# A change to a kernel

A Trainium2 kernel in Tile for eight cores. Each change is traced through the code before it is run; then its result is given, and at the end why.

## The inputs

From the reference program:

~~~python
kernel_name = 'mk_decoder_postln_d1_seqx_r8_066f24'
~~~

The reference program's inputs, by name, type and shape, before any split over the cores:

~~~text
x: bfloat16 [4, 256, 256]
ctx_512: bfloat16 [4, 256, 64]
L0_attn_w_qkv: bfloat16 [768, 256]
L0_attn_b_qkv: bfloat16 [768]
L0_attn_w_out: bfloat16 [256, 256]
L0_attn_b_out: bfloat16 [256]
L0_xattn_W0: bfloat16 [8, 64, 32]
L0_xattn_a_self0: bfloat16 [8, 32]
L0_xattn_a_neigh0: bfloat16 [8, 32]
L0_xattn_b0: bfloat16 [8, 32]
L0_xattn_W1: bfloat16 [8, 256, 32]
L0_xattn_a_self1: bfloat16 [8, 32]
L0_xattn_a_neigh1: bfloat16 [8, 32]
L0_xattn_b1: bfloat16 [8, 32]
L0_ffn_gate_w: bfloat16 [16, 256]
L0_ffn_expert_gate_w: bfloat16 [16, 176, 256]
L0_ffn_expert_up_w: bfloat16 [16, 176, 256]
L0_ffn_expert_down_w: bfloat16 [16, 256, 176]
L0_ffn_shared_gate_w: bfloat16 [704, 256]
L0_ffn_shared_up_w: bfloat16 [704, 256]
L0_ffn_shared_down_w: bfloat16 [256, 704]
L0_ffn_shared_expert_gate_w: bfloat16 [1, 256]
~~~

## The kernel

This version passes the check below. Parts that the changes do not touch are left out, as marked.

~~~python
import numpy as np, ml_dtypes
from concourse import mybir, bass
from concourse.libnrt import PhysicalAddress, logical_to_physical_core_id, get_dma_mask_from_physical
BF = mybir.dt.bfloat16
F32 = mybir.dt.float32
ALU = mybir.AluOpType
ACT = mybir.ActivationFunctionType
AX = mybir.AxisListType
NEG = -1.0e30
def input_shard_spec():
    b = ("core_a", "core_b")
    c = ("core_a", "core_b", "hbm")
# ... lines 13 to 22 left out
def dest(arm, r):
    lg = arm.logical - arm.logical % 8 + r
    ph = logical_to_physical_core_id(lg, arm.node_id_4, trn_type="TRN2")
    pa = PhysicalAddress.from_phys(ph, node_id=arm.node_id_4)
    return pa, get_dma_mask_from_physical(arm.pa.phys, ph)
def tables():
    bf = ml_dtypes.bfloat16
    ident = np.eye(128, dtype=np.float32)
    P = np.arange(128)
# ... lines 32 to 34 left out
    cs = lambda pos: (np.cos(pos[:, None] * freq[None]), np.sin(pos[:, None] * freq[None]))
# ... lines 36 to 38 left out
    ctf = np.concatenate([c0, c1, s0, s1] + dg + [e8], 1).astype(np.float32)
    pt, pf = [], []
    for p in range(2):
        rows = np.concatenate([64 * p + np.arange(64), 128 + 64 * p + np.arange(64)])
# ... lines 43 to 48 left out
def kernel(tc, ins, outs):
    nc = tc.nc
    V, S, P, T, SP = nc.vector, nc.scalar, nc.gpsimd, nc.tensor, nc.sync
    out = outs[0]
    g = lambda n: ins[n]
    ct_np, cf_np, pt_np, pf_np = tables()
    ctab_d = nc.inline_tensor(ct_np, name="ctab_d")
    ctf_d = nc.inline_tensor(cf_np, name="ctf_d")
# ... lines 57 to 69 stand in the diff
        every2 = sb.tile([128, 8, 1024], BF, name="every2")
        h0T = sb.tile([128, 256], BF, name="h0T")
        pair = sb.tile([128, 2, 256], BF, name="pair")
        res = sb.tile([128, 256], BF, name="res")
        every = sb.tile([128, 8, 256], BF, name="every")
        psp = SP.partition_id()
        pv = V.partition_id()
        pvec = V.snap(pv % 2)
        xb = sb.tile([128, 2, 256], BF, name="xb")
        SP.dma_start(out=xb[:], in_=g("x")[0].rearrange("(t p) d -> p t d", p=128))
        ctab = sb.tile([128, 136], BF, name="ctab")
        S.dma_start(out=ctab[:], in_=ctab_d[:, :])
# ... lines 82 to 84 left out
        S.activation(out=dum[:, 0:1], in_=pexp[:], func=ACT.Exp)
        ctf = sb.tile([128, 67], F32, name="ctf")
        S.dma_start(out=ctf[:], in_=ctf_d[:, :])
        wqkv = sb.tile([128, 6, 256], BF, name="wqkv")
        wq_v = g("L0_attn_w_qkv").rearrange("(t p) d -> p t d", p=128)
        SP.dma_start(out=wqkv[:, 2:6, :], in_=wq_v[:, 2:6, :])
        bq = sb.tile([1, 768], BF, name="bq")
        S.dma_start(out=bq[:], in_=g("L0_attn_b_qkv").rearrange("(t f) -> t f", t=1))
# ... lines 93 to 100 stand in the diff
        ptab = sb.tile([128, 384], BF, name="ptab")
        ptf = sb.tile([128, 2, 16], F32, name="ptf")
        SP.dma_start(out=ptf[:].rearrange("p t j -> p (t j)"), in_=ptf_d[bass.ds(psp % 2, 1), :, :].rearrange("a p f -> (a p) f"))
        SP.dma_start(out=ptab[:], in_=ptab_d[bass.ds(psp % 2, 1), :, :].rearrange("a p f -> (a p) f"))
        rows = sb.tile([1, 4, 256], BF, name="rows")
        wg = sb.tile([110, 2, 4, 256], BF, name="wg")
        for i, (ne, ns) in enumerate((("L0_ffn_expert_gate_w", "L0_ffn_shared_gate_w"), ("L0_ffn_expert_up_w", "L0_ffn_shared_up_w"))):
            ev = g(ne).rearrange("e f h -> (e f) h")
            SP.dma_start(out=wg[:, i, 0:3, :], in_=ev[0:330, :].rearrange("(c p) h -> p c h", p=110))
            SP.dma_start(out=wg[0:22, i, 3, :], in_=ev[330:352, :])
            SP.dma_start(out=wg[22:110, i, 3, :], in_=g(ns)[:, :])
        dn = sb.tile([128, 2, 440], BF, name="dn")
        for e in range(2):
            SP.dma_start(out=dn[:, :, e * 176:(e + 1) * 176], in_=g("L0_ffn_expert_down_w")[e].rearrange("(c p) f -> p c f", p=128))
        SP.dma_start(out=dn[:, :, 352:440], in_=g("L0_ffn_shared_down_w").rearrange("(c p) f -> p c f", p=128))
# ... lines 116 to 122 stand in the diff
            SP.dma_start(out=W1[:, c, :, :], in_=g("L0_xattn_W1")[:, c * 128:(c + 1) * 128, :].rearrange("h p o -> p h o"))
        ab1 = sb.tile([128, 2, 256], BF, name="ab1")
        SP.dma_start(out=ab1[:, 0, :], in_=g("L0_xattn_a_self1").rearrange("(t h) o -> t (h o)", t=1).to_broadcast([128, 256]))
        SP.dma_start(out=ab1[:, 1, :], in_=g("L0_xattn_a_neigh1").rearrange("(t h) o -> t (h o)", t=1).to_broadcast([128, 256]))
        gw = sb.tile([17, 256], BF, name="gw")
        SP.dma_start(out=gw[0:16, :], in_=g("L0_ffn_gate_w")[:, :])
        SP.dma_start(out=gw[16:17, :], in_=g("L0_ffn_shared_expert_gate_w")[:, :])
        ident = ctab[:, 0:128]
        dcol = ctab[:, 128:136]
        cosK = ctf[:, 0:32].rearrange("p (c j) -> p c j", c=2)
        sinK = ctf[:, 32:64].rearrange("p (c j) -> p c j", c=2)
        mask_q = ptab[:, 0:256]
        maskT0, maskT1 = ptab[:, 256:320], ptab[:, 320:384]
        def st(shape, dt, name):
            return sb.tile(shape, dt, name=name)
        ones = st([1, 256], BF, "ones")
        scr = st([128, 512], BF, "scr")
        identf = st([128, 128], F32, "identf")
        Ka = st([128, 2, 16, 32], BF, "Ka")
        Qa = st([128, 16, 32], BF, "Qa")
        Va = st([128, 2, 16, 17], BF, "Va")
        PT0 = st([128, 4, 2, 2, 128], BF, "PT0")
        PT1 = st([128, 4, 2, 2, 128], BF, "PT1")
        xT = st([128, 2, 256], BF, "xT")
        xTo = st([128, 2, 2, 64], BF, "xTo")
        wkvT = st([128, 2, 512], BF, "wkvT")
        wqT = st([128, 2, 256], BF, "wqT")
        woT = st([128, 2, 256], BF, "woT")
        KT = st([128, 4, 256], BF, "KT")
        QT = st([128, 4, 128], BF, "QT")
# ... lines 153 to 159 stand in the diff
        pr0 = st([64, 2, 8, 32], F32, "pr0")
        pr1 = st([128, 2, 2, 8, 32], F32, "pr1")
        wtp = [st([(64, 128)[l], l + 1, 4, 32], BF, f"wtp{l}") for l in range(2)]
        wsp = [st([(64, 128)[l], l + 1, 2, 4, 32], BF, f"wsp{l}") for l in range(2)]
        Lt = [st([128, 2, 128], BF, f"Lt{l}") for l in range(2)]
        Rt = [st([128, 256], BF, f"Rt{l}") for l in range(2)]
        R2 = st([128, 256], BF, "R2")
        e0 = st([128, 4, 2, 256], F32, "e0")
        fh = [st([128, 2, 8, 33], BF, f"fh{l}") for l in range(2)]
        fl = [st([128, 2, 8, 32], BF, f"fl{l}") for l in range(2)]
        gwT = st([128, 2, 17], BF, "gwT")
        ctSf = ctS[:].rearrange("f p c r -> f (p c r)")
        Qaf = Qa[:].rearrange("p h j -> p (h j)")
        Qa4 = Qa[:].rearrange("p (t i) j -> p t i j", t=4)
        MM = dict(skip_group_check=True)
        with tc.collective(replica_groups=[list(range(8))], shared_outs=[every1[:], every2[:], pair[:], every[:]], sems=4) as cc, \
                tc.manual_schedule(engines={mybir.EngineType.PE, mybir.EngineType.DVE, mybir.EngineType.Activation, mybir.EngineType.Pool}):
            V.memset(scr[:], 0.25)
            V.memset(ones[:], 1.0)
            V.memset(every[:], 0.0)
            P.memset(Ka[:, :, :, 16:32], 0.0)
# ... lines 181 to 274 stand in the diff
                    for b in range(2):
                        r0 = 32 * (i0 + b)
# ... lines 277 to 290 stand in the diff
                    T.matmul(c0[:, b, :, 0:64], lhsT=ident, rhs=maskT0.unsqueeze(1).to_broadcast([128, 2, 64]), start=True, stop=False, **MM)
                    T.matmul(c1[:, b], lhsT=ident, rhs=maskT1.unsqueeze(1).to_broadcast([128, 2, 64]), start=False, stop=False, **MM)
                for tt in range(2):
                    t = t0 + tt
                    for b in range(2):
                        r0 = 32 * (i0 + b)
                        T.matmul(c0[:, b, tt, :], lhsT=KT[r0:r0 + 32, t, 0:128], rhs=QT2[r0:r0 + 32, t, :], start=False, stop=True, tile_position=(r0, 0), **MM)
                    for b in range(2):
                        r0 = 32 * (i0 + b)
                        T.matmul(c1[:, b, tt, :], lhsT=KT[r0:r0 + 32, t, 128:256], rhs=QT2[r0:r0 + 32, t, 64:128], start=False, stop=True, tile_position=(r0, 0), **MM)
                S.activation(out=PT0[:, q], in_=c0, func=ACT.Exp, scale=0.25)
                S.activation(out=PT1[:, q, :, :, 64:128], in_=c1, func=ACT.Exp, scale=0.25)
            def pvmm(q):
                t0, i0 = 2 * (q // 2), 2 * (q % 2)
                for b in range(2):
                    for tt in range(2):
# ... lines 307 to 383 stand in the diff
            pvmm(3)
            rd = st([128, 16], F32, "rd")
# ... lines 386 to 392 stand in the diff
            oT = st([128, 2, 128], BF, "oT")
# ... lines 394 to 401 stand in the diff
                    stt = st([128, 1, 6], F32, "st" + nm)
                    V.bn_stats(out=stt[:, 0, :], in_=src)
                V.bn_aggr(out=mv[:], in_=stt[:])
                ve = st([128, 1], F32, "ve" + nm)
                V.tensor_scalar(out=ve[:], in0=mv[:, 1:2], scalar1=1e-5, scalar2=k, op0=ALU.add, op1=ALU.mult)
                rs = st([128, 1], F32, "rstd" + nm)
                P.tensor_tensor(out=rs[:], in0=ve[:], in1=pexp[:], op=ALU.pow)
                return mv, rs
# ... lines 410 to 416 stand in the diff
            rs1 = st([128, 1], F32, "rs1")
            nb1 = st([128, 1], F32, "nb1")
# ... lines 419 to 424 stand in the diff
            h1 = st([128, 256], F32, "h1")
            st2 = st([128, 2, 6], F32, "st2")
# ... lines 427 to 449 stand in the diff
                    V.reciprocal(out=rd[:], in_=hp[:, :, 32])
                    num, rdb = hp[:, :, 0:32], rd[:].unsqueeze(2).to_broadcast([128, 4, 32])
                    mn = wk.tile([128, 4, 32], F32, name="mn", tag="mn")
                    V.scalar_tensor_tensor(out=mn[:], in0=num, scalar=0.0, in1=rdb, op0=ALU.min, op1=ALU.mult)
                    ee = wk.tile([128, 4, 32], F32, name="ee", tag="ee")
                    S.activation(out=ee[:], in_=mn[:], func=ACT.Exp)
                    hx = wk.tile([128, 4, 32], F32, name="hx", tag="hx")
                    V.tensor_tensor(out=hx[:], in0=num, in1=rdb, op=ALU.mult)
                    cs = slice(k * 128, (k + 1) * 128)
# ... lines 459 to 467 stand in the diff
                        if k == 1:
                            S.activation(out=dum[:, 1:2], in_=ee[:, 0, 0:1], func=ACT.Silu)
            def fin(z, mx, act):
                zs = wk.tile([128, 2, 256], BF, name="zs", tag="zs")
                if act:
                    nm = wk.tile([128, 1], F32, name="nm", tag="nm")
                    V.tensor_scalar(out=nm[:], in0=mx[:, 1:2], scalar1=-1.0, scalar2=None, op0=ALU.mult)
                    S.activation(out=zs[:, 1, :], in_=z[:, 1, :], func=ACT.Identity, bias=nm[:, 0:1], scale=1.0)
                for j in range(2 - act):
                    V.tensor_scalar(out=zs[:, j, :], in0=z[:, j, :], scalar1=mx[:, j:j + 1], scalar2=None, op0=ALU.subtract)
                return zs
            def zp0(i):
                z = wk.tile([128, 2, 256], BF, name="z", tag="z")
                mx = wk.tile([128, 2], F32, name="mx", tag="mx")
                for j in range(2):
                    V.tensor_tensor_reduce(out=z[:, j, :], in0=e0[:, i, j, :], in1=Ab[:], scale=1.0, scalar=-3e38, op0=ALU.add, op1=ALU.max, accum_out=mx[:, j:j + 1])
                return fin(z, mx, 1 if i in (1, 2) else 0)
            g0 = Gat(0, zp0)
# ... lines 486 to 503 stand in the diff
                ms = [e for e in range(16) if mask >> e & 1]
                pm, sm = sum(1 << e for e in ms[:8]), sum(1 << e for e in ms[8:16])
                paS, _ = dest(arm, me)
# ... lines 507 to 524 stand in the diff
                ps = Wt[i]
                w0 = 32 * ((i + 1) % 4)
                for j in range(2):
                    T.matmul(ps[:, 0, j, :], lhsT=Lt[1][32 * i:32 * i + 32, j, :], rhs=Rt[1][32 * i:32 * i + 32, :], start=(j == 0), stop=True, tile_position=(32 * i, 0), **MM)
                    T.matmul(ps[:, 1, j, :], lhsT=dcol[w0:w0 + 32, 2 * i + j:2 * i + j + 1].to_broadcast([32, 128]), rhs=R2[w0:w0 + 32, :], start=False, stop=True, tile_position=(w0, 0), **MM)
                r = wk.tile([128, 2, 256], F32, name="r", tag="r")
                S.activation(out=r[:], in_=ps[:, 0], func=ACT.Relu, scale=0.8)
                z = wk.tile([128, 2, 256], BF, name="z", tag="z")
                mx = wk.tile([128, 2], F32, name="mx", tag="mx")
# ... lines 534 to 575 stand in the diff
                sls[r] = sl = wk.tile([128, 440], F32, name="sl", tag="sl")
                S.activation(out=sl[:], in_=gus[r][:, 0, 0:440], func=ACT.Silu)
            def Gh(r):
                hids[r] = hid = wk.tile([128, 440], BF, name="hid", tag="hid")
# ... lines 580 to 586 stand in the diff
                S.copy(out=hT[0:110], in_=hps[0:110])
# ... lines 588 to 606 stand in the diff
            V.tensor_scalar(out=dd[:], in0=lp[:, 0:16], scalar1=m8[:, 0:1], scalar2=None, op0=ALU.subtract)
            th = st([128, 17], F32, "th")
# ... lines 609 to 618 stand in the diff
            V.reciprocal(out=den[:], in_=den[:])
            V.scalar_tensor_tensor(out=den[:], in0=th[:, 0:16], scalar=1.0, in1=den[:], op0=ALU.add, op1=ALU.mult)
# ... lines 621 to 629 stand in the diff
            for r in range(8):
                Hh(r)
                if r + 2 < 8:
                    G(r + 2)
# ... lines 634 to 636 left out
                    Gh(r + 2)
            mv, rs = ln_stats(y2[:], "3")
            V.tensor_scalar(out=res[:], in0=y2[:], scalar1=mv[:, 0:1], scalar2=rs[:, 0:1], op0=ALU.subtract, op1=ALU.mult)
            for arm in tc.SwitchCoreId([mybir.EngineType.Pool]):
# ... lines 641 to 652 stand in the diff
~~~

## The check

Each version is built for the chip and then run in the instruction-level simulator with its race detector on. The run must end, and the outputs must be finite and agree with the reference within bounds. A version can fail by a data race, a semaphore race, a deadlock, NaN or inf, wrong values, a read of memory that it has not written, or a refusal by the build. The simulator fills memory that was never written with NaN and refuses most reads of bytes that still belong to an earlier tile. Tile gives a tile its slot at its first write; tiles of one tag take their slots in the order in which the code first writes them, while other ready work may be reordered; a deadlock over slots is found when the kernel is built. The race detector takes semaphore waits and drains, with what follows from them, as order. Queue order serves between TensorE's matmuls and transposes, except in the row-tile case below; on another engine it does not order a compute instruction's write after an earlier compute instruction's read, whatever the distance. It also counts as data races, when nothing orders them, two engines on one PSUM bank and 32-partition quadrant, reads included; two matmuls from different row tiles of one tiling mode into one bank and quadrant; and two Pool instructions in which different Q7 cores both read or both write the same 16 partitions, the cores being counted from each operand's start partition. A wait on an engine's compute instruction covers its earlier compute instructions. Most reads of SBUF or PSUM bytes last written under another tensor's name are refused, padding included.

## Change 1, to the kernel above

~~~diff
--- before.py
+++ after.py
@@ -57,13 +57,11 @@
     ptab_d = nc.inline_tensor(pt_np, name="ptab_d")
     ptf_d = nc.inline_tensor(pf_np, name="ptf_d")
     with tc.sbuf_pool(name="sb", bufs=1) as sb, tc.sbuf_pool(name="wk", bufs=3) as wk, \
-            tc.psum_pool(name="pb", bufs=2) as pb, tc.psum_pool(name="ps", bufs=2) as psd, tc.psum_pool(name="po", bufs=1) as po:
-        def big(dt=F32, shape=(128, 1024)):
-            return pb.tile(list(shape), dt, name="big", tag="big")
-        def om(tag, dt=F32, shape=(128, 512)):
-            return po.tile(list(shape), dt, name="om" + tag, tag=tag)
-        def sd(dt=F32, shape=(128, 512)):
-            return psd.tile(list(shape), dt, name="sd", tag="sd")
+            tc.psum_pool(name="pp", bufs=1) as pp:
+        cnt = [0]
+        def pt(bank, shape, dt=F32):
+            cnt[0] += 1
+            return pp.tile(list(shape), dt, name=f"p{cnt[0]}b{bank}", offset=2048 * bank)
         mine1 = sb.tile([128, 1760], BF, name="mine1")
         every1 = sb.tile([128, 8, 1760], BF, name="every1")
         mine2 = sb.tile([128, 1024], BF, name="mine2")
@@ -93,8 +91,9 @@
         SP.dma_start(out=wqkv[:, 0:2, :], in_=wq_v[:, 0:2, :])
         ctxb = sb.tile([128, 2, 64], BF, name="ctxb")
         S.dma_start(out=ctxb[:], in_=g("ctx_512")[0].rearrange("(t p) d -> p t d", p=128))
-        W0 = sb.tile([64, 8, 32], BF, name="W0")
-        P.dma_start(out=W0[:], in_=g("L0_xattn_W0").rearrange("h f o -> f h o"))
+        W0 = sb.tile([65, 8, 32], BF, name="W0")
+        P.dma_start(out=W0[0:64], in_=g("L0_xattn_W0").rearrange("h f o -> f h o"))
+        S.dma_start(out=W0[64:65], in_=g("L0_xattn_b0").rearrange("(t h) o -> t h o", t=1))
         ab0 = sb.tile([64, 2, 256], BF, name="ab0")
         P.dma_start(out=ab0[:, 0, :], in_=g("L0_xattn_a_self0").rearrange("(t h) o -> t (h o)", t=1).to_broadcast([64, 256]))
         P.dma_start(out=ab0[:, 1, :], in_=g("L0_xattn_a_neigh0").rearrange("(t h) o -> t (h o)", t=1).to_broadcast([64, 256]))
@@ -116,7 +115,6 @@
         wout = sb.tile([128, 2, 256], BF, name="wout")
         SP.dma_start(out=wout[:], in_=g("L0_attn_w_out").rearrange("(t p) d -> p t d", p=128))
         SP.dma_start(out=rows[:, 1, :], in_=g("L0_attn_b_out").rearrange("(t f) -> t f", t=1))
-        SP.dma_start(out=rows[:, 2, :], in_=g("L0_xattn_b0").rearrange("(t h) o -> t (h o)", t=1))
         SP.dma_start(out=rows[:, 3, :], in_=g("L0_xattn_b1").rearrange("(t h) o -> t (h o)", t=1))
         W1 = sb.tile([128, 2, 8, 32], BF, name="W1")
         for c in range(2):
@@ -153,7 +151,7 @@
         QT2 = st([128, 4, 128], BF, "QT2")
         kt = [st([128, 2, 16, 8, 2], F32, f"kt{i}") for i in range(2)]
         qt = [st([128, 16, 8, 2], F32, f"qt{i}") for i in range(2)]
-        ctS = st([64, 2, 2, 64], BF, "ctS")
+        ctS = st([65, 2, 2, 64], BF, "ctS")
         cto = st([64, 128], BF, "cto")
         wst0 = st([64, 2, 8], BF, "wst0")
         wst1 = st([128, 2, 2, 8], BF, "wst1")
@@ -181,94 +179,133 @@
             P.memset(Ka[:, :, :, 16:17], 1.0)
             P.memset(Qa[:, :, 16:32], 0.0)
             P.memset(Va[:, :, :, 16:17], 1.0)
-            def warm(n, c=512):
-                ps = sd()
+            def warm(n, bank, c=512):
+                ps = pt(bank, (128, 512))
                 for _ in range(n):
                     T.matmul(ps[:, 0:c], lhsT=scr[:, 0:128], rhs=scr[:, 0:c], start=True, stop=True, **MM)
-            warm(5)
-            xTp = big(BF, (128, 2, 256))
+            warm(5, 7)
+            V.memset(ctS[64:65], 1.0)
+            xTp = pt(0, (128, 2, 256), BF)
             for k in range(2):
                 for t in range(2):
                     T.transpose(xTp[:, k, t * 128:(t + 1) * 128], xb[:, t, k * 128:(k + 1) * 128], ident)
             V.tensor_copy(out=xT[:], in_=xTp[:])
-            wps = big(BF, (128, 2, 512))
-            for k in range(2):
+            V.tensor_copy(out=xTo[:], in_=xT[:].rearrange("p k (c q) -> p k c q", c=2)[:, :, :, bass.ds(pvec * 64, 64)])
+            for k in range(2):
+                wps = pt(1 + k, (128, 512), BF)
                 for t in range(4):
-                    T.transpose(wps[:, k, t * 128:(t + 1) * 128], wqkv[:, 2 + t, k * 128:(k + 1) * 128], ident)
-                    if t == 3 and k == 0:
-                        S.copy(out=wkvT[:, 0], in_=wps[:, 0])
-            V.tensor_copy(out=xTo[:], in_=xT[:].rearrange("p k (c q) -> p k c q", c=2)[:, :, :, bass.ds(pvec * 64, 64)])
-            V.tensor_copy(out=wkvT[:, 1], in_=wps[:, 1])
-            wqp = om("m", BF, (128, 2, 256))
+                    T.transpose(wps[:, t * 128:(t + 1) * 128], wqkv[:, 2 + t, k * 128:(k + 1) * 128], ident)
+                if k == 0:
+                    S.copy(out=wkvT[:, 0], in_=wps[:])
+                else:
+                    V.tensor_copy(out=wkvT[:, 1], in_=wps[:])
+            wqp = pt(3, (128, 2, 256), BF)
             for k in range(2):
                 for t in range(2):
                     T.transpose(wqp[:, k, t * 128:(t + 1) * 128], wqkv[:, t, k * 128:(k + 1) * 128], ident)
             S.copy(out=wqT[:], in_=wqp[:])
-            cps = sd(BF, (64, 256))
+            cps = pt(4, (64, 256), BF)
             for t in range(2):
                 T.transpose(cps[:, t * 128:(t + 1) * 128], ctxb[:, t, :], ident)
-            V.tensor_copy(out=ctS[:].rearrange("f p c r -> f c p r"), in_=cps[:].rearrange("f (c p r) -> f c p r", c=2, p=2))
-            V.tensor_copy(out=cto[:], in_=ctSf[:, bass.ds(pvec * 128, 128)])
-            kv = big(F32, (128, 2, 512))
+            V.tensor_copy(out=ctS[0:64].rearrange("f p c r -> f c p r"), in_=cps[:].rearrange("f (c p r) -> f c p r", c=2, p=2))
+            V.tensor_copy(out=cto[:], in_=ctSf[0:64, bass.ds(pvec * 128, 128)])
+            kv = [pt(5 + c, (128, 512)) for c in range(2)]
             for c in range(2):
+                T.matmul(kv[c][:], lhsT=ones[:, 0:128], rhs=bq[:, 256:768], start=True, stop=False)
                 for k in range(2):
-                    T.matmul(kv[:, c, :], lhsT=xT[:, k, c * 128:(c + 1) * 128], rhs=wkvT[:, k, :], start=(k == 0), stop=False)
-                T.matmul(kv[:, c, :], lhsT=ones[:, 0:128], rhs=bq[:, 256:768], start=False, stop=True)
-            qp = om("o", F32, (128, 256))
-            for k in range(2):
-                T.matmul(qp[:], lhsT=xTo[:, k, :, :].rearrange("p c r -> p (c r)"), rhs=wqT[:, k, :], start=(k == 0), stop=False)
-            T.matmul(qp[:], lhsT=ones[:, 0:128], rhs=bq[:, 0:256], start=False, stop=True)
-            P.tensor_tensor(out=pr0[:], in0=W0[:].unsqueeze(1).to_broadcast([64, 2, 8, 32]), in1=ab0[:].rearrange("f t (h o) -> f t h o", o=32), op=ALU.mult)
+                    T.matmul(kv[c][:], lhsT=xT[:, k, c * 128:(c + 1) * 128], rhs=wkvT[:, k, :], start=False, stop=(k == 1))
+            qp = pt(0, (128, 256))
+            T.matmul(qp[:], lhsT=ones[:, 0:128], rhs=bq[:, 0:256], start=True, stop=False)
+            for k in range(2):
+                T.matmul(qp[:], lhsT=xTo[:, k, :, :].rearrange("p c r -> p (c r)"), rhs=wqT[:, k, :], start=False, stop=(k == 1))
+            P.tensor_tensor(out=pr0[:], in0=W0[0:64].unsqueeze(1).to_broadcast([64, 2, 8, 32]), in1=ab0[:].rearrange("f t (h o) -> f t h o", o=32), op=ALU.mult)
             with nc.allow_low_precision("attention vectors as bf16 matmul operands"):
                 V.tensor_reduce(out=wst0[:], in_=pr0[:], axis=AX.X, op=ALU.add)
             P.memset(wtp[0][:], 0.0)
             P.memset(wsp[0][:], 0.0)
             P.tensor_copy(out=wtp[0][:, 0, :, 0:8], in_=wst0[:, 1, :].unsqueeze(1).to_broadcast([64, 4, 8]))
             P.tensor_copy(out=wsp[0][:, 0, :, :, 8], in_=wst0[:, 0, :].rearrange("f (i g) -> f g i", g=2))
-            def ffw(i, k):
-                ps = sd(BF, (128, 440))
+            for l in range(2):
+                P.memset(fh[l][:, :, :, 32:33], 1.0)
+            def ffw(i, k, bank):
+                ps = pt(bank, (128, 440), BF)
                 for c in range(4):
                     T.transpose(ps[:, c * 110:(c + 1) * 110], wg[:, i, c, k * 128:(k + 1) * 128], ident[0:110, 0:110])
                 S.copy(out=mine1[:, (i * 2 + k) * 440:(i * 2 + k + 1) * 440], in_=ps[:])
+            def prepL(l, rhs_k, bank):
+                ps = pt(bank, (128, 2, 128))
+                for gg in range(2):
+                    for k in range(l + 1):
+                        T.matmul(ps[:, gg, :], lhsT=wsp[l][:, k, gg].rearrange("f i r -> f (i r)"), rhs=rhs_k(k), start=(gg == 0 and k == 0), stop=True, **MM)
+                def fin():
+                    for gg in range(2):
+                        V.tensor_scalar(out=Lt[l][:, gg, :], in0=ps[:, gg, :], scalar1=ctf[:, 64 + gg:65 + gg], scalar2=None, op0=ALU.add)
+                return fin
+            def prepR(l, rhs_k, bank):
+                ps = pt(bank, (128, 256))
+                for k in range(l + 1):
+                    T.matmul(ps[:], lhsT=wtp[l][:, k].rearrange("f i r -> f (i r)"), rhs=rhs_k(k), start=(k == 0), stop=(k == l))
+                def fin():
+                    if l == 1:
+                        S.activation(out=R2[:], in_=ps[:], func=ACT.Copy, scale=0.2)
+                    V.tensor_scalar(out=Rt[l][:], in0=ps[:], scalar1=ctf[:, 66:67], scalar2=None, op0=ALU.add)
+                return fin
+            def e0pair(i, bank):
+                ps = pt(bank, (128, 2, 256))
+                for gg in range(2):
+                    T.matmul(ps[:, gg, :], lhsT=Lt[0][32 * i:32 * i + 32, gg, :], rhs=Rt[0][32 * i:32 * i + 32, :], start=(gg == 0), stop=True, tile_position=(32 * i, 0), **MM)
+                r = wk.tile([128, 2, 256], F32, name="r", tag="r")
+                S.activation(out=r[:], in_=ps[:], func=ACT.Relu, scale=0.8)
+                return lambda: V.scalar_tensor_tensor(out=e0[:, i], in0=ps[:], scalar=0.2, in1=r[:], op0=ALU.mult, op1=ALU.add)
+            def featsplit(l, ps):
+                pv_ = ps[:].rearrange("p s (h o) -> p s h o", o=32)
+                S.copy(out=fh[l][:, :, :, 0:32], in_=pv_)
+                return lambda: V.tensor_tensor(out=fl[l][:], in0=pv_, in1=fh[l][:, :, :, 0:32], op=ALU.subtract)
+            pl0 = prepL(0, lambda k: cto[:], 7)
+            pr0f = prepR(0, lambda k: ctSf[0:64], 1)
+            f0p = pt(2, (128, 2, 256))
+            for sl_ in range(2):
+                T.matmul(f0p[:, sl_, :], lhsT=ctSf[:, sl_ * 128:(sl_ + 1) * 128], rhs=W0[:].rearrange("f h o -> f (h o)"), start=(sl_ == 0), stop=True, **MM)
+            f0b = featsplit(0, f0p)
             def rope_mul(dst, src, tb):
                 V.tensor_tensor(out=dst.rearrange("p h d w -> p h (d w)"), in0=src.rearrange("p (h j) -> p h j", j=16), in1=tb.unsqueeze(1).to_broadcast([128, 16, 16]), op=ALU.mult)
             def rope_add(eng, dst, a, b):
                 eng.tensor_tensor(out=dst[:, :, 0:8], in0=a[:, :, :, 0], in1=b[:, :, :, 1], op=ALU.subtract)
                 eng.tensor_tensor(out=dst[:, :, 8:16], in0=b[:, :, :, 0], in1=a[:, :, :, 1], op=ALU.add)
-            rope_mul(kt[0][:, 0], kv[:, 0, 0:256], cosK[:, 0, :])
-            rope_mul(kt[1][:, 0], kv[:, 0, 0:256], sinK[:, 0, :])
+            rope_mul(kt[0][:, 0], kv[0][:, 0:256], cosK[:, 0, :])
+            rope_mul(kt[1][:, 0], kv[0][:, 0:256], sinK[:, 0, :])
             rope_add(P, Ka[:, 0], kt[0][:, 0], kt[1][:, 0])
-            rope_mul(kt[0][:, 1], kv[:, 1, 0:256], cosK[:, 1, :])
-            rope_mul(kt[1][:, 1], kv[:, 1, 0:256], sinK[:, 1, :])
+            rope_mul(kt[0][:, 1], kv[1][:, 0:256], cosK[:, 1, :])
+            rope_mul(kt[1][:, 1], kv[1][:, 0:256], sinK[:, 1, :])
             rope_add(V, Ka[:, 1], kt[0][:, 1], kt[1][:, 1])
             rope_mul(qt[0][:], qp[:], ptf[:, 0, :])
             rope_mul(qt[1][:], qp[:], ptf[:, 1, :])
             rope_add(V, Qa[:], qt[0][:], qt[1][:])
-            ffw(0, 0)
-            ffw(0, 1)
-            S.copy(out=Va[:, :, :, 0:16], in_=kv[:, :, 256:512].rearrange("p t (h d) -> p t h d", d=16))
-            ffw(1, 0)
-            ktp = om("m", BF, (128, 4, 256))
+            for c in range(2):
+                S.copy(out=Va[:, c, :, 0:16], in_=kv[c][:, 256:512].rearrange("p (h d) -> p h d", d=16))
+            ffw(0, 0, 3)
+            ktp = pt(4, (128, 4, 256), BF)
             for c in range(2):
                 for t in range(4):
                     T.transpose(ktp[:, t, c * 128:(c + 1) * 128], Ka[:, c].rearrange("p h j -> p (h j)")[:, t * 128:(t + 1) * 128], ident)
-            qtp = om("o", BF, (128, 4, 128))
+            qtp = pt(5, (128, 4, 128), BF)
             for t in range(4):
                 T.transpose(qtp[:, t, :], Qaf[:, t * 128:(t + 1) * 128], ident)
             V.tensor_copy(out=KT[:, 0:2], in_=ktp[:, 0:2])
             S.copy(out=QT[:], in_=qtp[:])
             S.copy(out=KT[:, 2:4], in_=ktp[:, 2:4])
+            pl0()
+            pr0f()
+            f0b()
+            P.memset(mine2[96:128, :], 0.0)
             P.memset(PT1[:, :, :, :, 0:64], 0.0)
-            P.memset(mine2[96:128, :], 0.0)
             for t in range(2):
                 P.tensor_tensor(out=pr1[:, t], in0=W1[:], in1=ab1[:, t, :].rearrange("f (h o) -> f h o", o=32).unsqueeze(1).to_broadcast([128, 2, 8, 32]), op=ALU.mult)
             P.memset(wtp[1][:], 0.0)
             P.memset(wsp[1][:], 0.0)
-            for l in range(2):
-                P.memset(fh[l][:, :, :, 32:33], 1.0)
-            def pass1(q):
+            def pass1(q, bank):
                 t0, i0 = 2 * (q // 2), 2 * (q % 2)
-                ps = big(F32, (128, 2, 2, 256))
+                ps = pt(bank, (128, 2, 2, 256))
                 for b in range(2):
                     T.matmul(ps[:, b], lhsT=ident, rhs=mask_q.unsqueeze(1).to_broadcast([128, 2, 256]), start=True, stop=False, **MM)
                 for tt in range(2):
@@ -277,14 +314,14 @@
                         T.matmul(ps[:, b, tt, :], lhsT=QT[r0:r0 + 32, t0 + tt, :], rhs=KT[r0:r0 + 32, t0 + tt, :], start=False, stop=True, tile_position=(r0, 0), **MM)
                 with nc.allow_low_precision("softmax max rounded to bf16"):
                     V.tensor_reduce(out=Qa4[:, t0:t0 + 2, i0:i0 + 2, 16].rearrange("p t i -> p i t"), in_=ps[:], axis=AX.X, op=ALU.max, negate=True)
-            def requeue(t0):
-                ps = om("m", BF, (128, 2, 128))
+            def requeue(t0, bank):
+                ps = pt(bank, (128, 2, 128), BF)
                 for t in range(2):
                     T.transpose(ps[:, t, :], Qaf[:, (t0 + t) * 128:(t0 + t + 1) * 128], ident)
                 S.copy(out=QT2[:, t0:t0 + 2], in_=ps[:])
-            def pass2(q):
+            def pass2(q, bank):
                 t0, i0 = 2 * (q // 2), 2 * (q % 2)
-                ps = big(F32, (128, 2, 512))
+                ps = pt(bank, (128, 2, 512))
                 c0 = ps[:, :, 0:256].rearrange("p b (t n) -> p b t n", t=2)
                 c1 = ps[:, :, 256:384].rearrange("p b (t n) -> p b t n", t=2)
                 for b in range(2):
@@ -307,77 +344,41 @@
                         h = 4 * (t0 + tt) + i0 + b
                         T.matmul(op[:, h, :], lhsT=PT0[:, q, b, tt, :], rhs=Va[:, 0, h, :], start=(h == 0), stop=False, **MM)
                         T.matmul(op[:, h, :], lhsT=PT1[:, q, b, tt, :], rhs=Va[:, 1, h, :], start=False, stop=True, **MM)
-            def prepL(l, rhs_k):
-                ps = sd(F32, (128, 2, 128))
-                for gg in range(2):
-                    for k in range(l + 1):
-                        T.matmul(ps[:, gg, :], lhsT=wsp[l][:, k, gg].rearrange("f i r -> f (i r)"), rhs=rhs_k(k), start=(gg == 0 and k == 0), stop=True, **MM)
-                for gg in range(2):
-                    V.tensor_scalar(out=Lt[l][:, gg, :], in0=ps[:, gg, :], scalar1=ctf[:, 64 + gg:65 + gg], scalar2=None, op0=ALU.add)
-            def prepR(l, rhs_k):
-                ps = sd(F32, (128, 256))
-                for k in range(l + 1):
-                    T.matmul(ps[:], lhsT=wtp[l][:, k].rearrange("f i r -> f (i r)"), rhs=rhs_k(k), start=(k == 0), stop=(k == l))
-                V.tensor_scalar(out=Rt[l][:], in0=ps[:], scalar1=ctf[:, 66:67], scalar2=None, op0=ALU.add)
-                if l == 1:
-                    S.activation(out=R2[:], in_=ps[:], func=ACT.Copy, scale=0.2)
-            def e0pair(i):
-                ps = sd(F32, (128, 2, 256))
-                for gg in range(2):
-                    T.matmul(ps[:, gg, :], lhsT=Lt[0][32 * i:32 * i + 32, gg, :], rhs=Rt[0][32 * i:32 * i + 32, :], start=(gg == 0), stop=True, tile_position=(32 * i, 0), **MM)
-                r = wk.tile([128, 2, 256], F32, name="r", tag="r")
-                S.activation(out=r[:], in_=ps[:], func=ACT.Relu, scale=0.8)
-                return lambda: V.scalar_tensor_tensor(out=e0[:, i], in0=ps[:], scalar=0.2, in1=r[:], op0=ALU.mult, op1=ALU.add)
-            def featmm(l, lhs, rhs, brow):
-                ps = sd(F32, (128, 2, 256))
-                for s in range(2):
-                    for k in range(l + 1):
-                        T.matmul(ps[:, s, :], lhsT=lhs(s, k), rhs=rhs(k), start=(s == 0 and k == 0), stop=False, **MM)
-                    T.matmul(ps[:, s, :], lhsT=ones[:, 0:128], rhs=brow, start=False, stop=True, **MM)
-                pv_ = ps[:].rearrange("p s (h o) -> p s h o", o=32)
-                S.copy(out=fh[l][:, :, :, 0:32], in_=pv_)
-                return lambda: V.tensor_tensor(out=fl[l][:], in0=pv_, in1=fh[l][:, :, :, 0:32], op=ALU.subtract)
-            pass1(0)
-            pass1(1)
-            ffw(1, 1)
-            prepL(0, lambda k: cto[:])
-            prepR(0, lambda k: ctSf)
-            requeue(0)
-            pass1(2)
-            with nc.allow_low_precision("attention vectors as bf16 matmul operands"):
-                for t in range(2):
-                    V.tensor_reduce(out=wst1[:, t], in_=pr1[:, t], axis=AX.X, op=ALU.add)
-            P.tensor_copy(out=wsp[1][:, :, :, :, 8], in_=wst1[:, 0].rearrange("f k (i g) -> f k g i", g=2))
-            P.tensor_copy(out=wtp[1][:, :, :, 0:8], in_=wst1[:, 1].unsqueeze(2).to_broadcast([128, 2, 4, 8]))
-            pass2(0)
-            dps = sd(BF, (128, 4, 256))
+            pass1(0, 0)
+            pass1(1, 2)
+            ffw(0, 1, 5)
+            ffw(1, 0, 6)
+            pass1(2, 0)
+            ffw(1, 1, 4)
+            requeue(0, 7)
+            dps = pt(5, (128, 4, 256), BF)
             for c in range(4):
                 for k in range(2):
                     T.transpose(dps[0:110, c, k * 128:(k + 1) * 128], dn[:, k, c * 110:(c + 1) * 110], ident)
             S.copy(out=mine2[0:110, :], in_=dps[0:110].rearrange("p c d -> p (c d)"))
             cc.remote_dma_broadcast_einops(every1[:], mine1[:], remote_sem=cc.sems[0], repeat="R p f -> S p R f")
             cc.remote_dma_broadcast_einops(every2[:], mine2[:], remote_sem=cc.sems[1], repeat="R p f -> S p R f")
-            pass1(3)
-            e0a = e0pair(0)
-            pass2(1)
-            requeue(2)
-            e0a()
-            op = po.tile([128, 16, 17], F32, name="op", tag="o")
+            pass1(3, 2)
+            pass2(0, 4)
+            requeue(2, 7)
+            pass2(1, 0)
+            op = pt(6, (128, 16, 17))
             pvmm(0)
-            e0a = e0pair(1)
-            pass2(2)
+            pass2(2, 4)
             pvmm(1)
-            e0a()
-            e0a = e0pair(2)
-            pass2(3)
-            e0a()
-            wops = sd(BF, (128, 2, 256))
+            e00 = e0pair(0, 2)
+            pass2(3, 0)
+            e01 = e0pair(1, 3)
+            e00()
+            pvmm(2)
+            wops = pt(7, (128, 2, 256), BF)
             for k in range(2):
                 for t in range(2):
                     T.transpose(wops[:, k, t * 128:(t + 1) * 128], wout[:, t, k * 128:(k + 1) * 128], ident)
+            e01()
             S.copy(out=woT[:], in_=wops[:])
-            pvmm(2)
-            y = om("m", F32, (128, 256))
+            e02 = e0pair(2, 4)
+            y = pt(5, (128, 256))
             for k in range(2):
                 T.matmul(y[:, k * 128:(k + 1) * 128], lhsT=xTo[:, k].rearrange("p c r -> p (c r)"), rhs=ident, start=(k == 0), stop=False, **MM)
             T.matmul(y[:], lhsT=ones[:, 0:128], rhs=rows[:, 1, :], start=False, stop=False, **MM)
@@ -386,7 +387,7 @@
             V.reciprocal(out=rd[:], in_=op[:, :, 16])
             ob = st([128, 16, 16], BF, "ob")
             V.tensor_tensor(out=ob[:], in0=op[:, :, 0:16], in1=rd[:].unsqueeze(2).to_broadcast([128, 16, 16]), op=ALU.mult)
-            ops_ = big(BF, (128, 2, 128))
+            ops_ = pt(0, (128, 2, 128), BF)
             obf = ob[:].rearrange("p h d -> p (h d)")
             for k in range(2):
                 T.transpose(ops_[:, k, :], obf[:, k * 128:(k + 1) * 128], ident)
@@ -394,8 +395,8 @@
             V.tensor_copy(out=oT[:], in_=ops_[:])
             for k in range(2):
                 T.matmul(y[:], lhsT=oT[:, k, :], rhs=woT[:, k, :], start=False, stop=(k == 1), **MM)
-            e0a = e0pair(3)
-            f0b = featmm(0, lambda s, k: ctSf[:, s * 128:(s + 1) * 128], lambda k: W0[:].rearrange("f h o -> f (h o)"), rows[:, 2, :])
+            e02()
+            e03 = e0pair(3, 3)
             def ln_stats(src, nm, k=1.0, stt=None):
                 mv = st([128, 2], F32, "mv" + nm)
                 if stt is None:
@@ -410,7 +411,9 @@
             mv, mrs = ln_stats(y[:], "1", 1e-20)
             ymx = st([128, 1], F32, "ymx")
             V.tensor_reduce(out=ymx[:], in_=y[:], axis=AX.X, op=ALU.max)
-            e0a()
+            with nc.allow_low_precision("attention vectors as bf16 matmul operands"):
+                V.tensor_reduce(out=wst1[:, 0], in_=pr1[:, 0], axis=AX.X, op=ALU.add)
+            P.tensor_copy(out=wsp[1][:, :, :, :, 8], in_=wst1[:, 0].rearrange("f k (i g) -> f k g i", g=2))
             Ab = st([128, 256], BF, "Ab")
             V.tensor_scalar(out=Ab[:].rearrange("n (p c r) -> n c p r", p=2, c=2), in0=y[:].rearrange("n (c p r) -> n c p r", c=2, p=2),
                             scalar1=ymx[:, 0:1], scalar2=mrs[:, 0:1], op0=ALU.subtract, op1=ALU.mult)
@@ -419,6 +422,7 @@
             P.tensor_scalar(out=rs1[:], in0=mrs[:], scalar1=1e-10, scalar2=None, op0=ALU.mult)
             P.tensor_tensor(out=nb1[:], in0=mv[:, 0:1], in1=rs1[:], op=ALU.mult)
             P.tensor_scalar(out=nb1[:], in0=nb1[:], scalar1=-1.0, scalar2=None, op0=ALU.mult)
+            e03()
             x1 = st([128, 256], F32, "x1")
             S.activation(out=x1[:], in_=y[:], func=ACT.Identity, bias=nb1[:, 0:1], scale=rs1[:, 0:1])
             h0 = st([128, 256], BF, "h0")
@@ -427,23 +431,32 @@
             class Gat:
                 def __init__(self, l, zpair):
                     self.l, self.zpair, self.z, self.a = l, zpair, {}, {}
-                    self.hp = [om("om"[k], F32, (128, 4, 33)) for k in range(2)]
+                    self.hp = [None, None]
+                    self.hb = ((6, 5), (7, 6))[l]
+                    self.zb = ((0, 1), (4, 5))[l]
                 def A(self, i):
                     self.z[i] = self.zpair(i)
                 def B(self, i):
-                    ps = sd(F32, (128, 2, 2, 128))
+                    ps = pt(self.zb[i % 2], (128, 2, 2, 128))
                     for j in range(2):
                         for s in range(2):
                             T.matmul(ps[:, j, s, :], lhsT=self.z[i][:, j, s * 128:(s + 1) * 128], rhs=ident, start=(j == 0 and s == 0), stop=True, **MM)
                     self.a[i] = wk.tile([128, 2, 2, 128], BF, name="aT", tag="aT")
                     S.activation(out=self.a[i][:], in_=ps[:], func=ACT.Exp)
                 def C(self, i):
+                    if i % 2 == 0:
+                        self.hp[i // 2] = pt(self.hb[i // 2], (128, 4, 33))
                     hp, l = self.hp[i // 2], self.l
                     for j in range(2):
                         h = 2 * i + j
                         for s in range(2):
                             T.matmul(hp[:, h % 4, :], lhsT=self.a[i][:, j, s, :], rhs=fh[l][:, s, h, :], start=(i % 2 == 0 and j == 0 and s == 0), stop=False, **MM)
                             T.matmul(hp[:, h % 4, 0:32], lhsT=self.a[i][:, j, s, :], rhs=fl[l][:, s, h, :], start=False, stop=True, **MM)
+                def X(self, k):
+                    cs = slice(k * 128, (k + 1) * 128)
+                    ps = pt((7, 4)[k], (128, 128), BF)
+                    T.transpose(ps[:], h0[:, cs], ident)
+                    V.tensor_copy(out=h0T[:, cs], in_=ps[:])
                 def E(self, k):
                     hp, l = self.hp[k], self.l
                     rd = wk.tile([128, 4], F32, name="rdt", tag="rdt")
@@ -459,9 +472,7 @@
                     dst = (h0, h1)[l][:, cs]
                     V.scalar_tensor_tensor(out=dst.rearrange("p (h o) -> p h o", o=32), in0=ee[:], scalar=-1.0, in1=hx[:], op0=ALU.add, op1=ALU.max)
                     if l == 0:
-                        ps = sd(BF, (128, 128))
-                        T.transpose(ps[:], h0[:, cs], ident)
-                        V.tensor_copy(out=h0T[:, cs], in_=ps[:])
+                        pass
                     else:
                         V.tensor_tensor(out=h1[:, cs], in0=h1[:, cs], in1=x1[:, cs], op=ALU.add)
                         V.bn_stats(out=st2[:, k, :], in_=h1[:, cs])
@@ -486,18 +497,32 @@
             g0.A(0)
             g0.A(1)
             g0.B(0)
-            f0b()
             g0.A(2)
             g0.B(1)
             g0.C(0)
             g0.A(3)
             g0.B(2)
             g0.C(1)
+            g0.B(3)
             g0.E(0)
-            g0.B(3)
             g0.C(2)
+            g0.X(0)
+            with nc.allow_low_precision("attention vectors as bf16 matmul operands"):
+                V.tensor_reduce(out=wst1[:, 1], in_=pr1[:, 1], axis=AX.X, op=ALU.add)
+            P.tensor_copy(out=wtp[1][:, :, :, 0:8], in_=wst1[:, 1].unsqueeze(2).to_broadcast([128, 2, 4, 8]))
             g0.C(3)
+            rps = pt(3, (128, 2, 32), BF)
+            for k in range(2):
+                T.transpose(rps[:, k, 0:17], gw[:, k * 128:(k + 1) * 128], ident[0:17, 0:17])
+            S.copy(out=gwT[:], in_=rps[:, :, 0:17])
+            S.copy(out=identf[:].rearrange("p (e q) -> p e q", e=8), in_=ident.rearrange("p (q e) -> p e q", e=8))
+            Wt = {}
+            def Wpre(i):
+                Wt[i] = pt((0, 2)[i % 2], (128, 2, 2, 256))
+                T.matmul(Wt[i][:, 1], lhsT=ident, rhs=Ab[:].unsqueeze(1).to_broadcast([128, 2, 256]), start=True, stop=False, **MM)
             g0.E(1)
+            Wpre(0)
+            g0.X(1)
             for arm in tc.SwitchCoreId([mybir.EngineType.Pool]):
                 me = arm.logical % 8
                 pa, mask = dest(arm, me ^ 1)
@@ -507,18 +532,14 @@
                 cc.remote_dma_fused([
                     bass.RemoteDMATransfer(dma_engine_mask=m_, srcs=[h0T[:]], dsts=[bass.Dst(pair[:, me % 2, :], rid=a_.rid, pnc=a_.pnc, write_sem=cc.sems[2].sem)], alu_op=bass.HOSTGEN_ALU_COPY)
                     for m_, a_ in ((pm, pa), (sm, paS))])
-            prepL(1, lambda k: h0T[:, k * 128:(k + 1) * 128])
+            pl1 = prepL(1, lambda k: h0T[:, k * 128:(k + 1) * 128], 7)
             W1f = lambda k: W1[:, k].rearrange("f h o -> f (h o)")
             prv = pair[:].rearrange("f s (k n) -> f s k n", k=2)
-            V.tensor_copy(out=identf[:], in_=ident)
-            rps = sd(BF, (128, 2, 32))
-            for k in range(2):
-                T.transpose(rps[:, k, 0:17], gw[:, k * 128:(k + 1) * 128], ident[0:17, 0:17])
-            V.tensor_copy(out=gwT[:], in_=rps[:, :, 0:17])
-            Wt = {}
-            def Wpre(i):
-                Wt[i] = big(F32, (128, 2, 2, 256))
-                T.matmul(Wt[i][:, 1], lhsT=ident, rhs=Ab[:].unsqueeze(1).to_broadcast([128, 2, 256]), start=True, stop=False, **MM)
+            pl1()
+            Wpre(1)
+            f1p = pt(6, (128, 2, 256))
+            for s in range(2):
+                T.matmul(f1p[:, s, :], lhsT=ones[:, 0:128], rhs=rows[:, 3, :], start=(s == 0), stop=False, **MM)
             def zp1(i):
                 if i not in Wt:
                     Wpre(i)
@@ -534,42 +555,47 @@
                 for j in range(2):
                     V.tensor_tensor_reduce(out=z[:, j, :], in0=ps[:, 1, j, :], in1=r[:, j, :], scale=1.0, scalar=-3e38, op0=ALU.add, op1=ALU.max, accum_out=mx[:, j:j + 1])
                 return fin(z, mx, 0)
-            Wpre(0)
-            Wpre(1)
             cc.wait_inc(cc.sems[2], 16, acquire=[pair[:]])
-            prepR(1, lambda k: prv[:, :, k, :])
+            prepR(1, lambda k: prv[:, :, k, :], 4)()
             g1 = Gat(1, zp1)
             g1.A(0)
             g1.A(1)
-            f1b = featmm(1, lambda s, k: prv[:, s, k, :], W1f, rows[:, 3, :])
+            for s in range(2):
+                for k in range(2):
+                    T.matmul(f1p[:, s, :], lhsT=prv[:, s, k, :], rhs=W1f(k), start=False, stop=(k == 1), **MM)
             g1.B(0)
+            f1b = featsplit(1, f1p)
+            g1.A(2)
             f1b()
-            g1.A(2)
             g1.B(1)
             g1.C(0)
             g1.A(3)
             g1.B(2)
             g1.C(1)
+            g1.B(3)
             g1.E(0)
-            g1.B(3)
             g1.C(2)
             g1.C(3)
             g1.E(1)
             mv, rs = ln_stats(None, "2", stt=st2)
             x2 = st([128, 256], F32, "x2")
             V.tensor_scalar(out=x2[:], in0=h1[:], scalar1=mv[:, 0:1], scalar2=rs[:, 0:1], op0=ALU.subtract, op1=ALU.mult)
-            warm(6)
-            xps = sd(F32, (128, 2, 128))
-            for k in range(2):
-                T.transpose(xps[:, k, :], x2[:, k * 128:(k + 1) * 128], identf[:])
+            warm(7, 1)
+            xps = pt(0, (128, 2, 128))
+            for k in range(2):
+                T.matmul(xps[:, k, :], lhsT=x2[:, k * 128:(k + 1) * 128], rhs=identf[:], start=(k == 0), stop=True, **MM)
             x2T = st([128, 2, 128], BF, "x2T")
             S.copy(out=x2T[:], in_=xps[:])
             x2l = st([128, 2, 128], BF, "x2l")
             V.tensor_tensor(out=x2l[:], in0=xps[:], in1=x2T[:], op=ALU.subtract)
             gus, sls, hids, hts = {}, {}, {}, {}
-            def G(r):
-                gus[r] = gu = big(F32, (128, 2, 512))
+            def G(r, part=3):
+                if part & 1:
+                    gus[r] = pt((2, 4)[r % 2], (128, 2, 512))
+                gu = gus[r]
                 for i in range(2):
+                    if not part >> i & 1:
+                        continue
                     for k in range(2):
                         T.matmul(gu[:, i, 0:440], lhsT=x2T[:, k, :], rhs=every1[:, r, (i * 2 + k) * 440:(i * 2 + k + 1) * 440], start=(k == 0), stop=(k == 1))
             def Gs(r):
@@ -580,7 +606,7 @@
                 for a, b, e in ((0, 176, 2 * r), (176, 352, 2 * r + 1), (352, 440, 16)):
                     V.scalar_tensor_tensor(out=hid[:, a:b], in0=gus[r][:, 1, a:b], scalar=wm[:, e:e + 1], in1=sls[r][:, a:b], op0=ALU.mult, op1=ALU.mult)
             def Hh(r):
-                hps = sd(BF, (128, 4, 128))
+                hps = pt(r % 2, (128, 4, 128), BF)
                 for c in range(4):
                     T.transpose(hps[0:110, c, :], hids[r][:, c * 110:(c + 1) * 110], ident)
                 hts[r] = hT = wk.tile([128, 4, 128], BF, name="hT", tag="hT")
@@ -588,19 +614,21 @@
             def D(r):
                 for c in range(4):
                     T.matmul(y2[:], lhsT=hts[r][0:110, c, :], rhs=every2[0:110, r, c * 256:(c + 1) * 256], start=False, stop=(r == 7 and c == 3), **MM)
-            lp = om("m", F32, (128, 17))
+            lp = pt(6, (128, 17))
             for k in range(2):
                 T.matmul(lp[:], lhsT=x2T[:, k, :], rhs=gwT[:, k, :], start=(k == 0), stop=False)
-            for k in range(2):
-                T.matmul(lp[:], lhsT=x2l[:, k, :], rhs=gwT[:, k, :], start=False, stop=(k == 1))
             cc.wait_inc(cc.sems[0], 16, acquire=[every1[:]])
             cc.wait_inc(cc.sems[1], 16, acquire=[every2[:]])
-            G(0)
-            y2 = po.tile([128, 256], F32, name="y2", tag="o")
+            G(0, 1)
+            for k in range(2):
+                T.matmul(lp[:], lhsT=x2l[:, k, :], rhs=gwT[:, k, :], start=False, stop=(k == 1))
+            G(0, 2)
+            y2 = pt(7, (128, 256))
             for k in range(2):
                 T.matmul(y2[:, k * 128:(k + 1) * 128], lhsT=x2T[:, k, :], rhs=ident, start=(k == 0), stop=False, **MM)
                 T.matmul(y2[:, k * 128:(k + 1) * 128], lhsT=x2l[:, k, :], rhs=ident, start=False, stop=False, **MM)
             G(1)
+            warm(5, 0)
             m8 = st([128, 8], F32, "m8")
             V.max(out=m8[:], in_=lp[:, 0:16])
             dd = st([128, 16], F32, "dd")
@@ -609,10 +637,10 @@
             S.activation(out=th[:, 0:16], in_=dd[:], func=ACT.Tanh, scale=0.5)
             S.activation(out=th[:, 16:17], in_=lp[:, 16:17], func=ACT.Tanh, scale=0.5)
             Gs(0)
+            V.memset(m8[:, 4:8], 3e38)
+            rep = st([128, 16], F32, "rep")
             lg = st([128, 16], F32, "lg")
             V.tensor_copy(out=lg[:], in_=lp[:, 0:16])
-            V.memset(m8[:, 4:8], 3e38)
-            rep = st([128, 16], F32, "rep")
             V.match_replace(out=rep[:], in_to_replace=m8[:], in_values=lg[:], imm_value=-3e38)
             den = st([128, 16], F32, "den")
             V.tensor_scalar(out=den[:], in0=th[:, 0:16], scalar1=-1.0, scalar2=1.0, op0=ALU.mult, op1=ALU.add)
@@ -621,9 +649,9 @@
             wm = st([128, 17], F32, "wm")
             ws = st([128, 1], F32, "ws")
             V.scalar_tensor_tensor(out=wm[:, 0:16], in0=rep[:], scalar=-2e38, in1=den[:], op0=ALU.is_le, op1=ALU.mult, accum_out=ws[:])
+            V.tensor_scalar(out=wm[:, 16:17], in0=th[:, 16:17], scalar1=0.5, scalar2=0.5, op0=ALU.mult, op1=ALU.add)
             V.reciprocal(out=ws[:], in_=ws[:])
             V.tensor_scalar(out=wm[:, 0:16], in0=wm[:, 0:16], scalar1=ws[:, 0:1], scalar2=None, op0=ALU.mult)
-            V.tensor_scalar(out=wm[:, 16:17], in0=th[:, 16:17], scalar1=0.5, scalar2=0.5, op0=ALU.mult, op1=ALU.add)
             Gh(0)
             Gs(1)
             Gh(1)
@@ -641,12 +669,12 @@
                 me = arm.logical % 8
                 pa, mask = dest(arm, 0)
                 ms = [e for e in range(16) if mask >> e & 1]
-                pm = sum(1 << e for e in ms[:8])
-                cc.remote_dma(every[:, me, :], res[:], remote_sem=cc.sems[3], pid=pa.pnc, routing_id=pa.rid, dma_engine_mask=pm)
+                base = (me % 2) * 64 + (me // 2) * 16
+                cc.remote_dma_fused([
+                    bass.RemoteDMATransfer(dma_engine_mask=1 << ms[e], srcs=[res[16 * e:16 * e + 16, :]], dsts=[bass.Dst(every[base:base + 16, e, :], rid=pa.rid, pnc=pa.pnc, write_sem=cc.sems[3].sem)], alu_op=bass.HOSTGEN_ALU_COPY)
+                    for e in range(8)])
                 if me == 0:
                     cc.wait_inc(cc.sems[3], 64, acquire=[every[:]])
-        ov = out.rearrange("b (c p r) d -> c r b p d", c=2, p=2)
-        ev = every[:].rearrange("r (b p) d -> r p b d", p=2)
-        for c in range(2):
-            for p in range(2):
-                (SP, S)[p].dma_start(out=ov[c, :, :, p, :], in_=ev[c * 64:(c + 1) * 64, p])
+        ov = out.rearrange("b (c p r e) d -> p (b c) r (e d)", c=2, p=2, e=8)
+        SP.dma_start(out=ov[0], in_=every[0:64].rearrange("q e d -> q (e d)"))
+        S.dma_start(out=ov[1], in_=every[64:128].rearrange("q e d -> q (e d)"))
~~~

### Trace

**Step 1. Hunks, in order.**
- Pools `pb`, `psd`, `po` give way to `pp`, with `pt(bank, shape)` at `offset=2048 * bank`, each tile with its own name.
- `W0` and `ctS` grow to 65 rows; row 64 holds `b0` and ones; `rows[:, 2]` is no longer loaded.
- Prologue: every PSUM tile gets a bank, the bias matmuls of `kv` and `qp` go first, and `prepL`, `prepR`, `f0p` and the `fh` memsets move up.
- Attention: banks for `pass1`, `pass2`, `requeue`, `ffw`, `dps`, `op`, `e0pair`, `wops`, `y`, `ops_`.
- `Gat`: `hb`, `zb`, a new method `X`; the `wst1` reductions, `rps` and `Wpre` move.
- `identf` becomes a permutation; `xps` comes from matmuls; `G` gets `part`; the router's order shifts.
- End: eight single-engine transfers, and a new output layout.

**Step 2. Tile sizes.** `(128,2,2,256)` and `(128,2,512)` in F32 take 4096 bytes, two banks. `ktp` and `dps` in BF take 2048 bytes. `f0p` takes 2048 and `(128,4,128)` BF 1024. The highest start is 7, always with a one-bank tile, so nothing leaves the 16 KiB.

**Step 3. Does an early tile still have a reader when its bank is written again, up to `pass1`?** PE, DVE, ACT and Pool are manually scheduled, so a late reader would make a cycle if it is issued behind work on its engine that depends on the new tile. Bank 0: `xTp` is read by the `xT` copy before `qp`, and `qp` by both `rope_mul` before `pass1(0, 0)`. Bank 1: `wps`, then `prepR`, whose `pr0f()` precedes `pass1(0, 0)`. Bank 2: `wps`, then `f0p`, closed by `f0b()`. Bank 3: `wqp` is copied before `ffw(0, 0, 3)`. Bank 4: `cps`, then `ktp`. Bank 5: `kv[0]` has its last read in the `Va` copy, ahead of `qtp`. Bank 7: warm, then `prepL`, closed by `pl0()` before `requeue(0, 7)`. No overlap.

**Step 4. The attention part.** `pass1(1, 2)` takes banks 2 and 3. `ffw(0, 1, 5)` follows the `QT` copy, and `ffw(1, 0, 6)` the last read of `kv[1]`. `pass2(0, 4)` takes 4 and 5 after the copies of `ffw(1, 1, 4)` and `dps`. `op` takes 6. `e0pair(0, 2)` follows the reduce of `pass1(3, 2)`. `e0pair(1, 3)` is read by `e01()` before `e0pair(3, 3)`. `e0pair(2, 4)` and `y` at 5 follow both Exp of `pass2(2, 4)`. `ops_` at 0 follows those of `pass2(3, 0)`. The order closes here too.

**Step 5. Row tiles in one bank?** Bank 3 takes row tile 32 from `e0pair(1, 3)` and row tile 96 from `e0pair(3, 3)`. ACT's Relu and `e01()` read the first tile in between, so the second must wait on their release. In `pass1`, index `b` selects both bank and `r0`, so one bank sees one row tile.

**Step 6. The gates.** For `g0`: B(0), B(1), B(2), B(3) use banks 0, 1, 0, 1, and each Exp comes before the reuse. `hp[0]` at 6 follows the reads of `op`; `hp[1]` at 5 follows `x1`, the last read of `y`. `X(0)` at 7 follows the `woT` copy and `X(1)` at 4 follows `e02()`. `rps` at 3 follows `e03()`. `Wpre(0)` takes 0 and 1 after B(2) and B(3).
For `g1`: `Wpre(1)` takes 2 and 3 after the `gwT` copy; `f1p` at 6 follows `g0.E(0)`; `prepR` at 4 is finished by the trailing `()` before B(0). `hp[0]` at 7 follows `pl1()`, and `hp[1]` at 6 follows `f1b()`, which stands before C(0). `Wpre(2)` follows both readers of `Wt[0]`. The `aT` tag has three slots: the fourth, at B(3), takes slot 0, last read in C(0). Closed.

**Step 7. Row 64 of `ctS` and `W0`.** `V.memset(ctS[64:65], 1.0)` starts at quadrant 64. `S.dma_start(out=W0[64:65]` brings [1,8,32], uncast as the old load into the BF `rows` was. `f0p` contracts 65 rows, which adds `b0` once. Other users slice `[0:64]`. All bytes are written before the read.

**Step 8. Moved producers.** `wsp[0]` and `wtp[0]` are filled before `pl0`; `fh` column 32 is set before `featsplit`. `wsp[1]` column 8 is filled before `prepL(1`, and `wtp[1]` before `prepR(1`. `mine2[96:128]` is zeroed before the copy into `mine2[0:110]`, a dependency that Tile tracks.

**Step 9. Accumulation bits.** `kv` and `qp` have `start=True` on the bias only. In `xps` k=0 clears the bank's bits and k=1 writes other columns, so it overwrites, as the Trainium skill's PSUM page states. `f1p` starts at s=0; s=1's bias overwrites clear columns and the later matmuls add. `lp` resumes after `G(0, 1)`, which uses bank 2, so its bits stand.

**Step 10. The FFN banks.** `G(0, 1)` runs i=0 and creates the tile; `G(0, 2)` runs i=1 on the same tile. `gus` alternates 2-3 and 4-5: `G(2)` at r=0 follows `Gh(0)`; the middle trip r=3 issues `G(5)` after `Gh(3)`; r=7 issues none. `warm(5, 0)` follows both readers of `xps`. `Hh` alternates 0 and 1, with the copy to `hT` between reuses. `y2` at 7 follows `g1.E(0)`; `lp` at 6 follows `g1.E(1)`.

**Step 11. Is the row order still right?** `identf[p, e*16+q] = ident[p, q*8+e]`, so column 16e+j of `xps` is token row 8j+e. `x2T`, `x2l`, `lp`, `y2`, `wm` and `res` all carry that order. Transfer e puts `res[16e+j]` at `every[base+j, e]`, which is row 8j+e. The output wants partition b·16+c·8+r, with j = c·8+r and row c·64+8r+e = 8j+e. For me=0 base is 0, for me=3 it is 64+16=80, for me=7 it is 112: p = me % 2 and b = me // 2 agree. The permutation cancels exactly.

**Step 12. Semaphore 3.** The old transfer used eight engines per core against a wait of 64, so one increment per engine. Now eight transfers with one engine each give 8 per core, 64 from eight cores. Regions are disjoint, and `ms` has at least eight entries since the old count was met.

**Step 13. Is the output DMA legal?** `ov[0]` is [8,8,2048]: (b c) merges because b's stride is twice c's, and (e d) is contiguous. The source is [64,2048]. The element counts agree and both walk in the same order, but the shapes differ. The Trainium skill does not say that a DMA needs equal shapes. This stays open as a builder risk.

**Step 14. fp32 matmul.** `x2` and `identf` are both F32, each column with a single one, so `xps` is a permuted copy. `S.copy` fills `identf` before it.

**Step 15. Weighing.** No bank has a reader after its next writer; the counts and the permutation agree. The riskiest new access is the read of `every` in a new layout, closed by `cc.wait_inc(cc.sems[3], 64, acquire=[every[:]])` and the index identity of step 11. What remains is the shape mismatch of step 13 and the builder's treatment of fixed offsets. The forecast is a pass.

Verdict before the run: it passes the check (chance of passing: 77 in 100).

### Result

The version passed the check.

## Why change 1 passed

A near version deadlocked:

~~~text
concourse.bass_interp.DeadlockException: Deadlock detected!
Tile p17b2_340 (needed by I-341, InstMatmult from kernel.py::309) is waiting for a slot of tag 'offset=4096 bytes=4096 bufs=1 align_bytes=32' of pool 'pp' (bufs=1); live tiles on the bytes of that tag's free slots: p12b2_282.
If tiles on the same bytes must be live at the same time, give one of them other bytes, for example with offset= or a larger ring window.
Core 0, ins I-342, InstMatmult from kernel.py::309 deadlocked waiting for instruction I-341, InstMatmult from kernel.py::309 to start in instruction I-342
[cut]
~~~

From that version to this one:

~~~diff
--- before.py
+++ after.py
@@ -297,4 +297,5 @@
             pl0()
             pr0f()
+            f0b()
             P.memset(mine2[96:128, :], 0.0)
             P.memset(PT1[:, :, :, :, 0:64], 0.0)
@@ -347,5 +348,4 @@
             pass1(1, 2)
             ffw(0, 1, 5)
-            f0b()
             ffw(1, 0, 6)
             pass1(2, 0)
~~~

Every PSUM tile now has fixed bytes from `offset=2048 * bank`, so a bank is free for its next writer only when the earlier tile's last reader has run. The place that the near version broke is bank 2. `f0p = pt(2, (128, 2, 256))` has a DVE reader, the subtraction that `featsplit` returns as `f0b`. Later `pass1(1, 2)` takes 4096 bytes from offset 4096, banks 2 and 3. The line that keeps this right is `f0b()` directly after `pr0f()`, ahead of `pass1(0, 0)`.

In the near version `f0b()` stood after `pass1(1, 2)` and `ffw(0, 1, 5)`. Counting `pt` calls, `f0p` is p12b2 and the second `pass1` tile is p17b2, exactly the pair the message names: p17b2 waits for the bytes on which p12b2 is live. The DVE is listed in `tc.manual_schedule`, so likely its queue held the `tensor_reduce` of `pass1(1, 2)` before the subtraction. The reduce needs matmuls that wait for the slot, and the slot needs the subtraction. The rule about live tiles on the same bytes comes from the message; the order comes from the code. Moving the call breaks the cycle. The FFN, router and output changes also passed.

On a chip. No chip run of this version is shown, and a pass in the simulator leaves that open.

The trace in hindsight. Step 3 decided it: "`f0p`, closed by `f0b()`" is the protection the near version lacked, and its premise of a cycle from a late reader is what the message shows. The banks of step 3 recount correctly, as do the 64 increments of step 12 and the row map of step 11. The pass settles the doubt of step 13, for the builder and simulator: the output DMA from [64,2048] to [8,8,2048] is accepted. It also settles the fixed-offset doubt of step 15. Step 12 inferred the length of `ms` from the old count of the passing kernel. Step 15 called the read of `every` the riskiest access; the near version's run shows that bank 2 was a closer place.

To carry over. When PSUM tiles move to fixed banks under a manual schedule, check for each reused bank that the earlier tile's last reader, including one deferred in a returned closure, is issued before any work on that reader's engine that depends on the new tile.
